# A change to a kernel

A Trainium2 kernel in raw Bass. Each change is traced through the code before it is run; then its result is given, and at the end why.

## The inputs

From the reference program:

~~~python
kernel_name = 'mk_conv_attn_hybrid_d2_conv_nchw256_r2_dcbaa4'
~~~

The reference program's inputs, by name, type and shape:

~~~text
x: float32 [4, 128, 32, 32]
L0_conv_Wq: float32 [16, 128]
L0_conv_bq: float32 [16]
L0_conv_Wk: float32 [16, 128]
L0_conv_bk: float32 [16]
L0_conv_Wv: float32 [128, 128]
L0_conv_bv: float32 [128]
L0_conv_gamma: float32 [1]
L1_attn_qkv_w: float32 [128, 2048]
L1_attn_qkv_b: float32 [2048]
L1_attn_lunchbox: float32 [128, 32]
L1_attn_proj_w: float32 [1024, 128]
L1_attn_proj_b: float32 [128]
L1_ffn_router_w: float32 [8, 128]
L1_ffn_w1: float32 [8, 341, 128]
L1_ffn_w2: float32 [8, 128, 341]
L1_ffn_w3: float32 [8, 341, 128]
~~~

## The kernel

This version passes the check below. Parts that the changes do not touch are left out, as marked.

~~~python
from contextlib import ExitStack
import concourse.bass as bass
from concourse import mybir
ALU = mybir.AluOpType
ACT = mybir.ActivationFunctionType
AX_X = mybir.AxisListType.X
F32 = mybir.dt.float32
F32R = mybir.dt.float32r
BF16 = mybir.dt.bfloat16
I32 = mybir.dt.int32
P = 128
C_IDENT = 0
C_LOW = 128
C_RANK = 129
C_BASE = 137
C_TILE = 145
FFN_MAX = 72
C_ROW = C_TILE + FFN_MAX
C_DIGIT = C_ROW + 1
C_IOTA = C_DIGIT + FFN_MAX
C_HIGH = C_IOTA + P
C_COLS = C_HIGH + 16
class Uses:
    def __init__(self, filled, drained, total, **first):
        self.filled, self.drained, self.total, self.first = filled, drained, total, first
    def before(self, i, use, n=0):
        return i * self.total + (self.first[use] + n + 1)
    def after(self, i, use, n=0):
        return i * self.total + (self.first[use] + n + 2)
    def full(self, i, use, n=0):
        return i * self.total + (self.first[use] + n + 1)
def conv_attn_moe_kernel(nc, x, cst, tri, tokid, pad_ids, wqk, bqk, wvT, bvB, gammaB, wq, bq, lunch, wvD, bvD, wp, bpB,
                         routerT, w13, w2T, out):
    IMAGES, C, N = x.shape
    TILES = N // P
    TOKENS = IMAGES * N
    DQK = 16
    STACK = 4 * DQK
    HEADS = wp.shape[1]
    EXPERTS = routerT.shape[1]
    HID2 = w13.shape[2]
    HID = HID2 // 2
    CHUNK = -(-HID // 3)
    REGION = TOKENS
    FFN_TILES = 2 * TOKENS // P + EXPERTS
    assert FFN_TILES == FFN_MAX
    RESULTS = 2 * TOKENS + 2 * EXPERTS * P
    HALVES = 2 * IMAGES
    SLOTS8 = 8
    GROUPS = FFN_TILES // SLOTS8
    assert GROUPS % 2 == 1
    AHEAD = 6
    H13 = 170
    W_A = HID2 // 2 + 1
    SLOTS = pad_ids.shape[0] * pad_ids.shape[1]
    HALF = N // 2
    VCOLS = C + 1
    ids_dram = nc.dram_tensor("ids_dram", [SLOTS, 1], I32, kind="Internal").ap()
    ln2_dram = nc.dram_tensor("ln2_dram", [TOKENS, C], F32, kind="Internal").ap()
    y_dram = nc.dram_tensor("y_dram", [RESULTS, C], F32, kind="Internal").ap()
    with ExitStack() as ctx:
        def sb(name, shape, dt=F32):
            return ctx.enter_context(nc.sbuf_tensor(name + "_sb", shape, dt))
        def psum(name, shape):
            return ctx.enter_context(nc.psum_tensor(name, shape, F32))
        def sem(name):
            return ctx.enter_context(nc.semaphore(name))
# ... lines 68 to 80 left out
        bpB_s = sb("bpB_s", [P, C])
# ... lines 82 to 101 left out
        t1 = sb("t1", [P, TILES, C])
# ... lines 103 to 107 left out
        ln1 = sb("ln1", [P, TILES, C])
        lnT = sb("lnT", [P, N])
        lnT_hi = sb("lnT_hi", [P, N], F32R)
        lnT_lo = sb("lnT_lo", [P, N], F32R)
# ... lines 112 to 163 left out
        def place(cols):
            used[0] += cols
            assert used[0] <= TILES * N
            return spare[:, used[0] - cols:used[0]]
# ... lines 168 to 184 left out
        K = TILES // 2
        A = [Uses(sem("a_filled0"), sem("a_drained0"), 6 + TILES, qk=0, xt=1, v=2, scores=3, rows=3 + TILES, ln2=4 + TILES, route=5 + TILES),
             Uses(sem("a_filled1"), sem("a_drained1"), 5 + TILES, qk=0, xt=1, v=2, scores=3, rows=3 + TILES, ln2=4 + TILES)]
        S = [Uses(sem("s_filled0"), sem("s_drained0"), K + 1 + HEADS // 2, scores=0, rank=K, weff=K + 1),
             Uses(sem("s_filled1"), sem("s_drained1"), K + HEADS // 2, scores=0, weff=K)]
        Cb = [Uses(sem("c_filled0"), sem("c_drained0"), K + 3, pv=0, ln1=K, qsum=K + 1, attn=K + 2),
              Uses(sem("c_filled1"), sem("c_drained1"), K + 2, pv=0, ln1=K, attn=K + 1)]
        def routed(bank, i, use):
            past = isinstance(i, int) and i == IMAGES - 1
            first = bank.first["ln2" if "ln2" in bank.first else "rank"]
            return i + 1, use, -first if past else 0
# ... lines 196 to 199 left out
        STACK_STEPS, MAX_STEPS, NORM_STEPS, GATE_STEPS = 3, 4, 24, 23
        LN1_STEP, SECOND_STEP, BOTH_STEP, SLOT_STEP = 8, 6, 11, 15
        LN2_STEP = (20, 24)
        G_STEP = (13, 16)
        setup, den_ready, tok_step, bias_added = sem("setup"), sem("den_ready"), sem("tok_step"), sem("bias_added")
        heads_made, weff_high, lnT_split = sem("heads_made"), sem("weff_high"), sem("lnT_split")
        MAX_BESIDE = [[0], [1], [2], [3], [4], [5], [6], [7]]
# ... lines 207 to 220 left out
        def experts_loop(eng, tile, begin=lambda group, groups: None):
            def body(first, groups):
                for j in range(groups * SLOTS8):
                    tile(first + j, j % SLOTS8, j)
            begin(0, 1)
            body(0, 1)
            for g in range((GROUPS - 3) // 2):
                begin(g * 2 + 1, 2)
                body(g * (2 * SLOTS8) + SLOTS8, 2)
            begin(GROUPS - 2, 2)
            body((GROUPS - 2) * SLOTS8, 2)
        def wait_apart(eng, s, value):
            eng.wait_ge(s, value)
            eng.sem_inc(waits_passed, 1)
        def at_least(eng, s, value):
            if not isinstance(value, int) or value > 0:
                eng.wait_ge(s, value)
        def gathered_value(t, k):
            return (t - k) * (16 // SLOTS8) + 16
# ... lines 240 to 257 left out
            def store_ln2(i):
                sp.wait_ge(norm_step, i * NORM_STEPS + NORM_STEPS)
                sp.dma_start(ln2_dram[bass.ds(i * N, N), :].rearrange("(n p) c -> p n c", p=P), ln2[:]).then_inc(ln2_stored, 16)
            def load_x(i):
                sp.wait_ge(A[1].filled, A[1].full(i - 1, "v"))
                sp.dma_start(xc[:], x[bass.ds(i, 1)].rearrange("i c n -> c (i n)")).then_inc(x_loaded, 16)
# ... lines 264 to 288 left out
        def _(pe):
            def mm(bank, lhsT, rhs, start=True, stop=True):
                return nc.tensor.matmul(bank, lhsT, rhs, start=start, stop=stop)
            def project_qk(i):
                pe.wait_ge(x_loaded, i * 16 + 16)
                for h in range(2):
                    pe.wait_ge(A[h].drained, A[h].before(i, "qk"))
                    mm(bank_a[h][:, :], wqk_s[:], xc[:, h * HALF:(h + 1) * HALF]).then_inc(A[h].filled, 1)
            def project_xt(i):
                for h in range(2):
                    pe.wait_ge(A[h].drained, A[h].before(i, "xt"))
                    for j in range(4):
                        n = 4 * h + j
                        last = nc.tensor.transpose(bank_a[h][:, j * C:(j + 1) * C], xc[:, n * P:(n + 1) * P], ident)
                    last.then_inc(A[h].filled, 1)
            def project_v(i):
                for h in range(2):
                    pe.wait_ge(A[h].drained, A[h].before(i, "v"))
                    for j in range(4):
                        n = 4 * h + j
                        last = mm(bank_a[h][:, j * C:(j + 1) * C], xc[:, n * P:(n + 1) * P], wvT_s[:])
                    last.then_inc(A[h].filled, 1)
            def scores_by_query(i, n):
                if n == 0:
                    pe.wait_ge(stack_step, i * STACK_STEPS + (STACK_STEPS + 1))
                for h in range(2):
                    pe.wait_ge(A[h].drained, A[h].before(i, "scores", n))
                    mm(bank_a[h][:, :], q_stack[0:STACK, n * P:(n + 1) * P],
                       k_stack[0:STACK, h * HALF:(h + 1) * HALF]).then_inc(A[h].filled, 1)
            def max_rows(i):
                pe.wait_ge(max_step, i * MAX_STEPS + MAX_STEPS)
                for h in range(2):
                    pe.wait_ge(A[h].drained, A[h].before(i, "rows"))
                    for j in range(4):
                        last = nc.tensor.transpose(bank_a[h][0:STACK + 2, j * P:(j + 1) * P], max_cols[:, 4 * h + j, :], ident)
                    last.then_inc(A[h].filled, 1)
            def scores_by_key(i, m):
                if m == 0:
                    for h in range(2):
                        pe.wait_ge(A[h].drained, A[h].after(i, "rows"))
                s = S[m % 2]
                pe.wait_ge(s.drained, s.before(i, "scores", m // 2))
                for h in range(2):
                    last = mm(bank_s[m % 2][:, h * HALF:(h + 1) * HALF], k_stack[:, m * P:(m + 1) * P],
                              q_stack[:, h * HALF:(h + 1) * HALF])
                last.then_inc(s.filled, 1)
            def weigh_values(i, n):
                if n == 0:
                    for s in S:
                        pe.wait_ge(s.drained, s.after(i, "scores", TILES // 2 - 1))
                c = Cb[n % 2]
                pe.wait_ge(c.drained, c.before(i, "pv", n // 2))
                for m in range(TILES):
                    last = mm(bank_c[n % 2][:, 0:VCOLS], probs[:, m, n * P:(n + 1) * P], v_ext[:, m, :],
                              start=(m == 0), stop=(m == TILES - 1))
                last.then_inc(c.filled, 1)
            def turn_half(bank, src, h):
                for j in range(4):
                    last = nc.tensor.transpose(bank[:, j * C:(j + 1) * C], src[:, 4 * h + j, :], ident)
                return last
            def turn_ln1(i, h):
                pe.wait_ge(norm_step, i * NORM_STEPS + LN1_STEP // 2 * (h + 1))
                pe.wait_ge(Cb[h].drained, Cb[h].before(i, "ln1"))
                turn_half(bank_c[h], ln1, h).then_inc(Cb[h].filled, 1)
            def head_sums(i):
                for h in range(2):
                    pe.wait_ge(Cb[h].drained, Cb[h].after(i, "ln1"))
                for hd in range(HEADS):
                    last = mm(bank_c[0][:, 2 * hd:2 * hd + 2], wq_s[:, hd * P:(hd + 1) * P], ln1_sum[:, :])
                last.then_inc(Cb[0].filled, 1)
            def head_weight(i, hd):
                pe.wait_ge(norm_step, i * NORM_STEPS + G_STEP[hd // 4])
                s = S[hd % 2]
                pe.wait_ge(s.drained, s.before(i, "weff", hd // 2))
                for h in range(2):
                    for n, (g, w) in enumerate(((g_wv_hi, wp_hi), (g_wv_hi, wp_lo), (g_wv_lo, wp_hi))):
                        last = mm(bank_s[hd % 2][:, h * HALF:(h + 1) * HALF], g[:, hd, :],
                                  w[:, 4 * h:4 * h + 4, :].rearrange("p k c -> p (k c)"), start=(n == 0), stop=(n == 2))
                last.then_inc(s.filled, 1)
            def biases(i):
                for h in range(2):
                    pe.wait_ge(Cb[h].drained, Cb[h].before(i, "attn"))
                    for hd in range(4):
                        mm(bank_c[h][:, hd * C:(hd + 1) * C], g_bv[:, 4 * h + hd:4 * h + hd + 1].broadcast_to([P, P]),
                           wp_sum[:], start=(hd == 0), stop=False)
            def linear_attention(i, h, k):
                if k == 0:
                    pe.wait_ge(lnT_split, 2 * i + 2)
                    for s in S:
                        pe.wait_ge(s.drained, s.after(i, "weff", 2 * h + 1))
                for n, (t, w) in enumerate(((lnT_hi, weff_hi), (lnT_hi, weff_lo), (lnT_lo, weff_hi))):
                    last = mm(bank_c[h][:, :], t[:, k:N:HEADS], w[:, k, 4 * h:4 * h + 4, :].rearrange("p h c -> p (h c)"),
                              start=False, stop=(k == HEADS - 1 and n == 2))
                if k == HEADS - 1:
                    last.then_inc(Cb[h].filled, 1)
            def turn_ln2(i, h):
                pe.wait_ge(norm_step, i * NORM_STEPS + LN2_STEP[h])
                pe.wait_ge(A[h].drained, A[h].before(*routed(A[h], i, "ln2")))
                turn_half(bank_a[h], ln2, h).then_inc(A[h].filled, 1)
            def route(i, h):
                if h == 0:
                    pe.wait_ge(A[0].drained, A[0].before(*routed(A[0], i, "route")))
                pe.wait_ge(A[h].drained, A[h].after(*routed(A[h], i, "ln2")))
                for n in range(4 * h, 4 * h + 4):
                    last = mm(bank_a[0][:, n * EXPERTS:(n + 1) * EXPERTS], lnT[:, n * P:(n + 1) * P], routerT_s[:])
                if h == 1:
                    last.then_inc(A[0].filled, 1)
            def rank(i):
                pe.wait_ge(gate_step, i * GATE_STEPS + BOTH_STEP)
                pe.wait_ge(S[0].drained, S[0].before(*routed(S[0], i, "rank")))
                W = TILES * EXPERTS
                flat = both[:].rearrange("p n e -> p (n e)")
                mm(bank_s[0][:, 0:W], tri_s[:, 0:P], flat, stop=False)
                for n in range(1, TILES):
                    mm(bank_s[0][:, n * EXPERTS:W], tri_s[:, P:2 * P], flat[:, 0:W - n * EXPERTS], start=False, stop=False)
                for n in range(TILES):
                    last = mm(bank_s[0][:, W:W + EXPERTS], tri_s[:, P:2 * P], both[:, n, :], start=False, stop=(n == TILES - 1))
                last.then_inc(S[0].filled, 1)
            def pass_routing():
                for bank, uses in ((A[0], 2), (A[1], 1), (S[0], 1)):
                    pe.wait_ge(bank.drained, bank.before(0, "rank" if bank is S[0] else "ln2"))
                    pe.sem_inc(bank.filled, uses)
                    pe.sem_inc(bank.drained, uses)
            def image(i, first=False, last=False):
                for n in range(TILES):
                    weigh_values(i, n)
                    if first and n == 0:
                        pass_routing()
                    if not first and n == 3:
                        for h in range(2):
                            turn_ln2(i - 1, h)
                    if not first and n == 4:
                        for h in range(2):
                            route(i - 1, h)
                if not last:
                    project_qk(i + 1)
                    project_xt(i + 1)
                if first:
                    pe.wait_ge(loaded["attn"], 16 * 7)
                    pe.wait_ge(heads_made, 5)
                turn_ln1(i, 0)
                if not first:
                    rank(i - 1)
                turn_ln1(i, 1)
                head_sums(i)
                if not last:
                    project_v(i + 1)
                for hd in range(HEADS):
                    head_weight(i, hd)
                    if not last:
                        for n in MAX_BESIDE[hd]:
                            scores_by_query(i + 1, n)
                    if hd == 3:
                        biases(i)
                    if hd >= 4:
                        for k in (2 * (hd - 4), 2 * (hd - 4) + 1):
                            linear_attention(i, 0, k)
                if not last:
                    max_rows(i + 1)
                for k in range(HEADS):
                    linear_attention(i, 1, k)
                    if not last:
                        scores_by_key(i + 1, k)
# ... lines 452 to 472 left out
            def turn_x(t, k):
                at_least(pe, x_lo_ready, t - 1)
                pe.wait_ge(gathered[k], gathered_value(t, k))
                nc.tensor.transpose(bank_a[k % 2][:, 0:P], x_rows[k], ident).then_inc(x_turned, 1)
            def hidden13(t, k, e):
                pe.wait_ge(x_lo_ready, t + 1)
                at_least(pe, hidden_ready, t - 1)
                hi, lo = x_hi[k % 2], x_lo[k % 2]
                for h, cols in enumerate((slice(0, W_A), slice(W_A, HID2))):
                    dst = bank_s[k % 2][:, H13 + cols.start:H13 + cols.stop]
                    for n, (x_part, w_part) in enumerate(((hi, w13_hi), (hi, w13_lo), (lo, w13_hi))):
                        last = mm(dst, x_part[:], w_part.rearrange("p (e h) -> p e h", h=HID2)[:, bass.ds(e, 1), cols].rearrange("p a h -> p (a h)"), start=(n == 0), stop=(n == 2))
                last.then_inc(h13_ready, 1)
            def turn_hidden(t, k):
                pe.wait_ge(hidden_ready, t + 1)
                at_least(pe, hiddenT_ready, t)
                for c in range(3):
                    last = nc.tensor.transpose(bank_c[0][0:CHUNK, c * P:(c + 1) * P], hidden[k % 2][:, c * CHUNK:(c + 1) * CHUNK], ident)
                last.then_inc(hidden_turned, 1)
            def result(t, k, e):
                pe.wait_ge(hiddenT_ready, t + 1)
                at_least(pe, y_kept, t)
                for c in range(3):
                    rows = min(CHUNK, HID - c * CHUNK)
                    last = mm(bank_c[1][:, 0:C], hiddenT[k % 2][0:rows, c, :],
                              w2_s[c][0:rows, bass.ds(e, 1), :].rearrange("p a c -> p (a c)"), start=(c == 0), stop=(c == 2))
                last.then_inc(y_ready, 1)
            def tile(t, k, j):
                hidden13(t, k, experts[j + 2])
                if not isinstance(t, int) or t + 2 < FFN_TILES:
                    turn_x(t + 2, (k + 2) % SLOTS8)
                if not isinstance(t, int) or t >= 1:
                    turn_hidden(t - 1, (k - 1) % SLOTS8)
                if not isinstance(t, int) or t >= 2:
                    result(t - 2, (k - 2) % SLOTS8, experts[j])
            experts = []
            def load_experts(group, groups):
                bits = (EXPERTS - 1).bit_length()
                numbers = nc.values_load_multi_w_load_instructions(table[0:1, bass.ds(group, groups)], engines=[mybir.EngineType.PE],
                                                                   min_val=0, max_val=EXPERTS ** (SLOTS8 + 2) - 1)[1]
                experts[:] = [(number >> (bits * j)) & (EXPERTS - 1) for n, number in enumerate(numbers)
                              for j in range(2 if n else 0, SLOTS8 + 2)]
# ... lines 515 to 540 left out
        def _(act):
            def stack_sums(i):
                for h in range(2):
                    act.wait_ge(A[h].filled, A[h].full(i, "qk"))
                    act.wait_ge(stack_step, i * STACK_STEPS + 1)
                    nc.scalar.activation(qk_sum[:, h * HALF:(h + 1) * HALF], bank_a[h][:, :], ACT.Identity,
                                         bias=vec_s[:, 0:1]).then_inc(A[h].drained, 1)
            def keep_xt(i):
                for h in range(2):
                    if not isinstance(i, int) or i > 0:
                        act.wait_ge(Cb[h].drained, Cb[h].after(i - 1, "pv", K - 1))
                    act.wait_ge(A[h].filled, A[h].full(i, "xt"))
                    nc.scalar.copy(xt[:, 4 * h:4 * h + 4, :], bank_a[h][:, :].rearrange("p (n c) -> p n c", c=C)).then_inc(A[h].drained, 1)
            def max_rows(i):
                for h in range(2):
                    act.wait_ge(A[h].filled, A[h].full(i, "rows"))
                    nc.scalar.copy(q_stack[STACK:STACK + 2, h * HALF:(h + 1) * HALF],
                                   bank_a[h][STACK:STACK + 2, :]).then_inc(A[h].drained, 1)
            def exps(i, m):
                s = S[m % 2]
                act.wait_ge(s.filled, s.full(i, "scores", m // 2))
                nc.scalar.activation(probs[:, m, :], bank_s[m % 2][:, :], ACT.Exp, scale=DQK ** -0.5).then_inc(s.drained, 1)
            def split_w13(part):
                act.wait_ge(w13_loaded, 16)
                for c in Cb:
                    act.wait_ge(c.filled, c.full(IMAGES - 1, "attn"))
                nc.scalar.copy(w13_hi[:, part], w13_raw[:, part]).then_inc(w13_parts, 1)
            def keep_ln1T(i):
                for h in range(2):
                    act.wait_ge(Cb[h].filled, Cb[h].full(i, "ln1"))
                    nc.scalar.activation(lnT[:, h * HALF:(h + 1) * HALF], bank_c[h][:, :], ACT.Identity,
                                         accum_out=ln1_sum[:, h:h + 1]).then_inc(Cb[h].drained, 1)
            def keep_weff(i):
                for hd in range(HEADS):
                    s = S[hd % 2]
                    act.wait_ge(s.filled, s.full(i, "weff", hd // 2))
                    nc.scalar.copy(weff_hi[:, :, hd, :], bank_s[hd % 2][:, :].rearrange("p (k c) -> p k c", c=C)).then_inc(weff_high, 1)
            def keep_ln2T(i, h):
                act.wait_ge(A[h].filled, A[h].full(*routed(A[h], i, "ln2")))
                nc.scalar.copy(lnT[:, h * HALF:(h + 1) * HALF], bank_a[h][:, :]).then_inc(A[h].drained, 1)
            def gate_exps(i):
                act.wait_ge(gate_step, i * GATE_STEPS + SECOND_STEP)
                nc.scalar.activation(prob[:].rearrange("p n e -> p (n e)"), logit[:].rearrange("p n e -> p (n e)"), ACT.Exp)
                nc.scalar.activation(second[:], lesser[:], ACT.Exp).then_inc(exp_ready, 1)
            def image(i, first=False, last=False):
                if not first:
                    for h in range(2):
                        keep_ln2T(i - 1, h)
                    gate_exps(i - 1)
                if not last:
                    stack_sums(i + 1)
                    keep_xt(i + 1)
                keep_ln1T(i)
                keep_weff(i)
                if not last:
                    max_rows(i + 1)
                    for m in range(TILES):
                        exps(i + 1, m)
# ... lines 599 to 612 left out
            def silu(t, k):
                act.wait_ge(h13_ready, t + 1)
                at_least(act, hidden_ready, t - 1)
                nc.scalar.activation(silu1[k % 2], bank_s[k % 2][:, H13:H13 + HID], ACT.Silu).then_inc(silu_ready, 1)
            def high_part(t, k):
                act.wait_ge(x_turned, t + 1)
                at_least(act, h13_ready, t - 1)
                nc.scalar.copy(x_hi[k % 2][:], bank_a[k % 2][:, 0:P]).then_inc(x_hi_ready, 1)
            def keep_y(t, k):
                act.wait_ge(y_ready, t + 1)
                if not isinstance(t, int) or t >= SLOTS8:
                    act.wait_ge(scattered[k], scattered_value(t, k) - 16)
                nc.scalar.copy(y_rows[k], bank_c[1][:, 0:C]).then_inc(y_kept, 1)
            def tile(t, k, j):
                silu(t, k)
                if not isinstance(t, int) or t + 2 < FFN_TILES:
                    high_part(t + 2, (k + 2) % SLOTS8)
                if not isinstance(t, int) or t >= 2:
                    keep_y(t - 2, (k - 2) % SLOTS8)
# ... lines 632 to 636 left out
            for h in range(HALVES):
                act.wait_ge(y_loaded[h], 32)
                for j in range(4):
                    last = nc.scalar.activation(y_in[:, h, 1, j, :], y_in[:, h, 1, j, :], ACT.Copy, scale=gates[:, 1, 4 * h + j:4 * h + j + 1])
                last.then_inc(y_scaled, 1)
        @block.vector
        def _(dve):
            V = nc.vector
            def step(ins, s, start, n):
                ins.then_inc(s, 1)
                dve.wait_ge(s, start + n)
            def bcast_e(ap):
                return ap.unsqueeze(2).broadcast_to([P, TILES, EXPERTS])
            def make_stacks(i):
                s0 = i * STACK_STEPS + 1
                for h in range(2):
                    dve.wait_ge(A[h].drained, A[h].after(i, "qk"))
                step(V.tensor_copy(qk_hi[:], qk_sum[:]), stack_step, s0, 1)
                for k, (dst, lo) in enumerate(((q_stack, 0), (k_stack, STACK))):
                    rows = slice(lo, lo + STACK)
                    V.scalar_tensor_tensor(out=dst[0:STACK, :], in0=qk_hi[rows, :].bitcast(F32), scalar=cst_s[rows, C_LOW:C_LOW + 1],
                                           in1=qk_sum[rows, :], op0=ALU.mult, op1=ALU.add).then_inc(stack_step, 1)
            def keep_v(i):
                for h in range(2):
                    dve.wait_ge(A[h].filled, A[h].full(i, "v"))
                    V.scalar_tensor_tensor(out=v_ext[:, 4 * h:4 * h + 4, 0:C], in0=bank_a[h][:, :].rearrange("p (n c) -> p n c", c=C),
                                           scalar=vec_s[:, 1:2], in1=gbv[:].unsqueeze(1).broadcast_to([P, 4, C]),
                                           op0=ALU.mult, op1=ALU.add).then_inc(A[h].drained, 1)
            def row_max(i, n):
                for h in range(2):
                    dve.wait_ge(A[h].filled, A[h].full(i, "scores", n))
                    V.reduce_max(row_max2[:, n, h:h + 1], bank_a[h][:, :], AX_X).then_inc(A[h].drained, 1)
            def negate_max(i):
                s0 = i * MAX_STEPS
                for h in range(2):
                    dve.wait_ge(A[h].drained, A[h].after(i, "scores", TILES - 1))
                step(V.tensor_reduce(neg_max[:], row_max2[:], AX_X, ALU.max, negate=True), max_step, s0, 1)
                step(V.tensor_copy(neg_max_hi[:], neg_max[:]), max_step, s0, 2)
                V.tensor_copy(max_cols[:, :, STACK], neg_max_hi[:].bitcast(F32)).then_inc(max_step, 1)
                V.tensor_tensor(max_cols[:, :, STACK + 1], neg_max[:], neg_max_hi[:].bitcast(F32), ALU.subtract).then_inc(max_step, 1)
            def attended(i, n):
                c = Cb[n % 2]
                dve.wait_ge(c.filled, c.full(i, "pv", n // 2))
                s0 = (i * TILES) + n
                V.reciprocal(rden[:, n:n + 1], bank_c[n % 2][:, C:VCOLS]).then_inc(den_ready, 1)
                dve.wait_ge(den_ready, s0 + 1)
                V.scalar_tensor_tensor(out=t1[:, n, :], in0=bank_c[n % 2][:, 0:C], scalar=rden[:, n:n + 1],
                                       in1=xt[:, n, :], op0=ALU.mult, op1=ALU.add).then_inc(c.drained, 1)
            def norm_vars(i, tiles, first, eps):
                wait_apart(dve, norm_step, i * NORM_STEPS + (first + 1))
                for n in range(tiles.start, tiles.stop):
                    last = V.bn_aggr(mean_var[:, n, :], stats[:, n, :])
                step(last, norm_step, i * NORM_STEPS, first + 2)
                V.tensor_scalar(var_eps[:, tiles], mean_var[:, tiles, 1], eps, None, ALU.add).then_inc(norm_step, 1)
            def normalise(i, src, dst, tiles, which):
                dve.wait_ge(rstd_ready, i * 4 + (which + 1))
                for n in range(tiles.start, tiles.stop):
                    last = V.tensor_scalar(dst[:, n, :], src(n), mean_var[:, n, 0:1], rstd[:, n:n + 1], ALU.subtract, ALU.mult)
                last.then_inc(norm_step, 1)
            def t1_stats(i, n):
                c = Cb[n % 2]
                dve.wait_ge(c.drained, c.after(i, "pv", n // 2))
                last = V.bn_stats(stats[:, n, :], t1[:, n, :])
                if n % 4 == 3:
                    last.then_inc(norm_step, 1)
            def head_weights(i):
                s0 = i * NORM_STEPS
                dve.wait_ge(Cb[0].filled, Cb[0].full(i, "qsum"))
                V.tensor_reduce(qsum[:], bank_c[0][:, 0:2 * HEADS].rearrange("p (h t) -> p h t", t=2), AX_X, ALU.add).then_inc(Cb[0].drained, 1)
                dve.wait_ge(Cb[0].drained, Cb[0].after(i, "qsum"))
                step(V.tensor_tensor(qsum[:], qsum[:], nbq[:], ALU.add), norm_step, s0, 9)
                step(V.tensor_scalar(g_head[:], qsum[:], lunch_sum[:, 0:1], None, ALU.mult), norm_step, s0, 10)
                V.tensor_tensor(g_bv[:], g_head[:], bvD_s[:], ALU.mult)
                for half in range(2):
                    hs = slice(4 * half, 4 * half + 4)
                    step(V.tensor_tensor(g_wv[:, hs], wvD_s[:, hs], g_head[:, hs].unsqueeze(2).broadcast_to([P, 4, C]), ALU.mult),
                         norm_step, s0, 11 + 3 * half)
                    step(V.tensor_copy(g_wv_hi[:, hs], g_wv[:, hs]), norm_step, s0, 12 + 3 * half)
                    V.tensor_tensor(g_wv_lo[:, hs], g_wv[:, hs], g_wv_hi[:, hs].bitcast(F32), ALU.subtract).then_inc(norm_step, 1)
            def low_weff(i, hd):
                s = S[hd % 2]
                dve.wait_ge(weff_high, i * HEADS + (hd + 1))
                V.tensor_tensor(weff_lo[:, :, hd, :], bank_s[hd % 2][:, :].rearrange("p (k c) -> p k c", c=C),
                                weff_hi[:, :, hd, :].bitcast(F32), ALU.subtract).then_inc(s.drained, 1)
            def linear_attended(i):
                dve.wait_ge(bias_added, i + 1)
                for h in range(2):
                    dve.wait_ge(Cb[h].filled, Cb[h].full(i, "attn"))
                    V.tensor_tensor(t2[:, bass.ds(i * TILES + 4 * h, 4), :], bank_c[h][:, :].rearrange("p (n c) -> p n c", c=C),
                                    t1[:, 4 * h:4 * h + 4, :], ALU.add).then_inc(Cb[h].drained, 1)
                    wait_apart(dve, Cb[h].drained, Cb[h].after(i, "attn"))
                    for n in range(4 * h, 4 * h + 4):
                        last = V.bn_stats(stats[:, n, :], t2[:, bass.ds(i * TILES + n, 1), :])
                    last.then_inc(norm_step, 1)
                    norm_vars(i, slice(4 * h, 4 * h + 4), 16 + 4 * h, 1e-5)
                    if h == 0:
                        norm2(i, 0)
            def norm2(i, h):
                if h == 0:
                    wait_apart(dve, ln2_stored, 16 * i + 16)
                normalise(i, lambda n: t2[:, bass.ds(i * TILES + n, 1), :], ln2, slice(4 * h, 4 * h + 4), 2 + h)
            mx, z, wmax, den = (small[:, k, :] for k in range(4))
            rev = cst_s[:, C_RANK:C_RANK + EXPERTS].unsqueeze(1).broadcast_to([P, TILES, EXPERTS])
            flat = "p n e -> p (n e)"
            def gate_chain(i, from_step):
                done = [from_step]
                def at(ins):
                    done[0] += 1
                    step(ins, gate_step, i * GATE_STEPS, done[0])
                return at
            def shift_logits(i):
                at = gate_chain(i, 0)
                psl = bank_a[0][:, 0:TILES * EXPERTS].rearrange("p (n e) -> p n e", e=EXPERTS)
                dve.wait_ge(A[0].filled, A[0].full(*routed(A[0], i, "route")))
                at(V.tensor_reduce(mx, psl, AX_X, ALU.max))
                V.tensor_tensor(logit[:], psl, bcast_e(mx), ALU.subtract).then_inc(A[0].drained, 1)
                dve.wait_ge(A[0].drained, A[0].after(*routed(A[0], i, "route")))
            def pick_equal_to_max(at, src, k):
                at(V.scalar_tensor_tensor(out=tie[:], in0=src, scalar=0.0, in1=rev, op0=ALU.is_equal, op1=ALU.mult))
                at(V.tensor_reduce(wmax, tie[:], AX_X, ALU.max))
                at(V.tensor_tensor(pick[:, k], tie[:], bcast_e(wmax), ALU.is_equal))
            def pick_first(i):
                at = gate_chain(i, 1)
                pick_equal_to_max(at, logit[:], 0)
                at(V.scalar_tensor_tensor(out=others[:].rearrange(flat), in0=pick[:, 0].rearrange(flat), scalar=-3.0e38,
                                          in1=logit[:].rearrange(flat), op0=ALU.mult, op1=ALU.add))
            def pick_second(i):
                at = gate_chain(i, 5)
                at(V.tensor_reduce(lesser[:], others[:], AX_X, ALU.max))
                at(V.tensor_tensor(others[:], others[:], bcast_e(lesser[:]), ALU.subtract))
                pick_equal_to_max(at, others[:], 1)
                at(V.tensor_tensor(both[:], pick[:, 0], pick[:, 1], ALU.add))
            def set_gates(i):
                at = gate_chain(i, SLOT_STEP)
                g = [gates[:, k, bass.ds(i * TILES, TILES)] for k in range(2)]
                at(V.tensor_reduce(z, prob[:], AX_X, ALU.add))
                at(V.reciprocal(z, z))
                at(V.tensor_tensor(second[:], second[:], z, ALU.mult))
                at(V.tensor_tensor(den, z, second[:], ALU.add))
                at(V.tensor_scalar(den, den, 1e-9, None, ALU.add))
                at(V.reciprocal(den, den))
                at(V.tensor_tensor(g[0], z, den, ALU.mult))
                at(V.tensor_tensor(g[1], second[:], den, ALU.mult))
            def set_slots(i):
                at = gate_chain(i, BOTH_STEP)
                W = TILES * EXPERTS
                dve.wait_ge(exp_ready, i + 1)
                dve.wait_ge(S[0].filled, S[0].full(*routed(S[0], i, "rank")))
                at(V.tensor_tensor(logit[:], bank_s[0][:, 0:W].rearrange("p (n e) -> p n e", e=EXPERTS),
                                   base[:].unsqueeze(1).broadcast_to([P, TILES, EXPERTS]), ALU.add))
                V.tensor_tensor(base[:], bank_s[0][:, W:W + EXPERTS], base[:], ALU.add).then_inc(S[0].drained, 1)
                at(V.tensor_tensor(pick[:], pick[:], logit[:].unsqueeze(1).broadcast_to([P, 2, TILES, EXPERTS]), ALU.mult))
                slot_f = small[:, 6:8, :].rearrange("p k n -> p (k n)")
                at(V.tensor_reduce(slot_f, pick[:].rearrange("p k n e -> p (k n) e"), AX_X, ALU.add))
                dve.wait_ge(tok_step, i + 1)
                at(V.tensor_copy(slots[:], slot_f))
            def image(i, first=False, last=False):
                half_a, half_b, t1_tile = slice(0, 4), slice(4, 8), lambda n: t1[:, n, :]
                for n in range(TILES):
                    attended(i, n)
                    if n >= 1:
                        t1_stats(i, n - 1)
                    if n == 1 and not first:
                        norm2(i - 1, 1)
                    if n == 4:
                        norm_vars(i, half_a, 0, 1e-5)
                    if n == 5:
                        if not first:
                            shift_logits(i - 1)
                        normalise(i, t1_tile, ln1, half_a, 0)
                    if n == 6 and not first:
                        pick_first(i - 1)
                t1_stats(i, TILES - 1)
                norm_vars(i, half_b, 4, 1e-5)
                if not first:
                    pick_second(i - 1)
                normalise(i, t1_tile, ln1, half_b, 1)
                if not last:
                    make_stacks(i + 1)
                if not first:
                    set_slots(i - 1)
                head_weights(i)
                if not last:
                    keep_v(i + 1)
                for hd in range(HEADS):
                    if not last:
                        for n in MAX_BESIDE[hd]:
                            row_max(i + 1, n)
                        if MAX_BESIDE[hd] and MAX_BESIDE[hd][-1] == TILES - 1:
                            negate_max(i + 1)
                    low_weff(i, hd)
                linear_attended(i)
                if not first and not last:
                    set_gates(i - 1)
            V.memset(max_cols[:], 0.0).then_inc(consts_made, 1)
            V.memset(v_ext[:, :, C:VCOLS], 1.0).then_inc(consts_made, 1)
            V.memset(k_stack[STACK:STACK + 2, :].bitcast(F32), 1.0).then_inc(consts_made, 1)
            for bank in (*A, *S, *Cb):
                dve.sem_inc(bank.drained, 1)
            for s, by in ((stack_step, 1), (tok_step, 1), (ln2_stored, 16)):
                dve.sem_inc(s, by)
            dve.wait_ge(loaded["wqk"], 48)
            dve.wait_ge(loaded["cst"], 32)
            dve.wait_ge(loaded["wv"], 32)
            V.tensor_scalar(gbv[:], bvB_s[:], vec_s[:, 1:2], None, ALU.mult).then_inc(consts_made, 1)
            dve.wait_ge(consts_made, 4)
            make_stacks(0)
            keep_v(0)
            for n in range(TILES):
                row_max(0, n)
# ... lines 847 to 855 left out
            dve.wait_ge(heads_made, 4)
            V.tensor_tensor(wp_lo[:], wp_raw, wp_hi[:].bitcast(F32), ALU.subtract).then_inc(heads_made, 1)
            image(0, first=True)
            for i in range(1, IMAGES - 1):
# ... lines 860 to 866 left out
            def ready_token(t, k):
                V.tensor_scalar(tok_slot[:, k:k + 1], ids[:, bass.ds(t, 1)], TOKENS - 1, None, ALU.bitwise_and).then_inc(slot_ready, 1)
            def ready_result(t, k):
                if not isinstance(t, int) or t >= SLOTS8:
                    dve.wait_ge(scattered[k], scattered_value(t, k) - 16)
                V.tensor_scalar(id_slot[:, k:k + 1], ids[:, bass.ds(t, 1)], 0, None, ALU.bitwise_or)
            marks = [0]
            def then(ins):
                marks[0] += 1
                step(ins, table_step, 0, marks[0])
            then(V.tensor_tensor(counts_before[:], base[:], cst_s[:, C_BASE:C_BASE + EXPERTS], ALU.subtract))
            W = TILES * EXPERTS
            dve.wait_ge(S[0].filled, S[0].full(*routed(S[0], IMAGES - 1, "rank")))
# ... lines 880 to 900 left out
            V.tensor_tensor(others[:], bank_s[0][:, 0:W].rearrange("p (n e) -> p n e", e=EXPERTS),
                            packed[:].unsqueeze(1).broadcast_to([P, TILES, EXPERTS]), ALU.add).then_inc(S[0].drained, 1)
            dve.wait_ge(S[0].drained, S[0].after(*routed(S[0], IMAGES - 1, "rank")))
            at(V.tensor_tensor(pick[:], pick[:], others[:].unsqueeze(1).broadcast_to([P, 2, TILES, EXPERTS]), ALU.mult))
            at(V.tensor_reduce(last_place[:, 0, :], pick[:].rearrange("p k n e -> p (k n) e"), AX_X, ALU.add))
# ... lines 906 to 914 left out
            V.tensor_tensor(of_tile[:, :, 2, :], of_tile[:, :, 0, :],
                            cst_s[:, C_HIGH:C_HIGH + 2 * TILES].unsqueeze(2).broadcast_to([P, 2 * TILES, FFN_TILES]), ALU.mult).then_inc(placed, 1)
            dve.wait_ge(exp_ready, IMAGES)
            set_gates(IMAGES - 1)
# ... lines 919 to 921 left out
            F = FFN_TILES
# ... lines 923 to 946 left out
            def low_part(t, k):
                dve.wait_ge(x_hi_ready, t + 1)
                V.tensor_tensor(x_lo[k % 2][:], bank_a[k % 2][:, 0:P], x_hi[k % 2][:].bitcast(F32), ALU.subtract).then_inc(x_lo_ready, 1)
            def multiply(t, k):
                dve.wait_ge(silu_ready, t + 1)
                at_least(dve, hidden_turned, t - 1)
                V.tensor_tensor(hidden[k % 2][:, 0:HID], silu1[k % 2], bank_s[k % 2][:, H13 + HID:H13 + HID2], ALU.mult).then_inc(hidden_ready, 1)
            def keep_hiddenT(t, k):
                dve.wait_ge(hidden_turned, t + 1)
                at_least(dve, y_ready, t - 1)
                V.tensor_copy(hiddenT[k % 2][0:CHUNK], bank_c[0][0:CHUNK, 0:3 * P].rearrange("p (k n) -> p k n", n=P)).then_inc(hiddenT_ready, 1)
            def tile(t, k, j):
                multiply(t, k)
                if not isinstance(t, int) or t + 2 < FFN_TILES:
                    low_part(t + 2, (k + 2) % SLOTS8)
                if not isinstance(t, int) or t >= 1:
                    keep_hiddenT(t - 1, (k - 1) % SLOTS8)
                if not isinstance(t, int) or t + AHEAD + 1 < FFN_TILES:
                    ready_token(t + AHEAD + 1, (k + AHEAD + 1) % SLOTS8)
                if not isinstance(t, int) or t + 1 < FFN_TILES:
                    ready_result(t + 1, (k + 1) % SLOTS8)
# ... lines 968 to 971 left out
            def add_first(h):
                dve.wait_ge(y_loaded[h], 32)
                for j in range(4):
                    n = 4 * h + j
                    last = V.scalar_tensor_tensor(out=y_in[:, h, 0, j, :], in0=y_in[:, h, 0, j, :], scalar=gates[:, 0, n:n + 1],
                                                  in1=t2[:, n, :], op0=ALU.mult, op1=ALU.add)
                last.then_inc(y_added, 1)
            def keep_out(h):
                dve.wait_ge(y_turned, h + 1)
                V.tensor_copy(y_out[h], bank_a[h % 2][:, :]).then_inc(out_kept, 1)
# ... lines 982 to 987 left out
        def _(pool):
            G = nc.gpsimd
            G.memset(minus_half[:], -0.5).then_inc(pool_made, 1)
            pool.wait_ge(pool_made, 1)
            def rstds(i, which):
                tiles, step_ready = slice(4 * (which % 2), 4 * (which % 2) + 4), (3, 7, 19, 23)[which]
                pool.wait_ge(norm_step, i * NORM_STEPS + step_ready)
                G.tensor_tensor(rstd[:, tiles], var_eps[:, tiles], minus_half[:, tiles], ALU.pow).then_inc(rstd_ready, 1)
            def scatter_ids(i):
                wait_apart(pool, gate_step, i * GATE_STEPS + SLOT_STEP)
                for k in range(2 * TILES):
                    G.indirect_dma_start(ids_dram, bass.IndirectOffsetOnAxis(ap=slots[:, k:k + 1], axis=0),
                                         tok[:, k:k + 1], None).then_inc(ids_stored, 16)
                wait_apart(pool, ids_stored, 16 * 2 * TILES * (i + 1))
                G.tensor_scalar(tok[:], tok[:], float(N), None, ALU.add).then_inc(tok_step, 1)
                pool.wait_ge(tok_step, i + 2)
            pool.wait_ge(ids_cleared, 16)
            pool.wait_ge(loaded["attn"], 16 * 7)
            pool.wait_ge(loaded["tok"], 16)
            def image(i, first=False):
                for which in range(2):
                    rstds(i, which)
                for h in range(2):
                    wait_apart(pool, Cb[h].drained, Cb[h].after(i, "ln1"))
                G.tensor_copy(lnT_hi[:], lnT[:]).then_inc(lnT_split, 1)
                pool.wait_ge(lnT_split, 2 * i + 1)
                G.tensor_tensor(lnT_lo[:], lnT[:], lnT_hi[:].bitcast(F32), ALU.subtract).then_inc(lnT_split, 1)
                G.tensor_tensor(t1[:], t1[:], bpB_s[:].unsqueeze(1).broadcast_to([P, TILES, C]), ALU.add).then_inc(bias_added, 1)
                if not first:
                    scatter_ids(i - 1)
                for which in range(2, 4):
                    rstds(i, which)
            image(0, first=True)
            for i in range(1, IMAGES):
                image(i)
            for k, part in enumerate((slice(0, 4 * HID2), slice(4 * HID2, W13))):
                pool.wait_ge(w13_parts, k + 1)
                G.tensor_tensor(w13_lo[:, part], w13_raw[:, part], w13_hi[:, part].bitcast(F32), ALU.subtract).then_inc(w13_low, 1)
            def gather(t, k):
                if not isinstance(t, int) or t >= SLOTS8:
                    pool.wait_ge(x_turned, t - (SLOTS8 - 1))
                wait_apart(pool, slot_ready, t + 1)
                G.indirect_dma_start(x_rows[k], None, ln2_dram, bass.IndirectOffsetOnAxis(ap=tok_slot[:, k:k + 1], axis=0)).then_inc(gathered[k], 16)
            def scatter(t, k):
                wait_apart(pool, y_kept, t + 1)
                G.indirect_dma_start(y_dram, bass.IndirectOffsetOnAxis(ap=id_slot[:, k:k + 1], axis=0), y_rows[k], None).then_inc(scattered[k], 16)
            def tile(t, k, j):
                if not isinstance(t, int) or t + AHEAD < FFN_TILES:
                    gather(t + AHEAD, (k + AHEAD) % SLOTS8)
                scatter(t, k)
            pool.wait_ge(ids_stored, 16 * 2 * TILES * (IMAGES - 1))
            pool.wait_ge(ln2_stored, 16 * IMAGES + 16)
            pool.wait_ge(rows_ready, 1)
            G.indirect_dma_start(ids_rows[:], None, ids_dram.rearrange("(a b) c -> a (b c)", b=P),
                                 bass.IndirectOffsetOnAxis(ap=tile_row[0:FFN_TILES, :], axis=0)).then_inc(ids_loaded, 16)
            pool.wait_ge(w13_low, 2)
            for t in range(AHEAD):
                gather(t, t)
            experts_loop(pool, tile)
def host_layout(np, ml, d):
    f = {k: np.ascontiguousarray(np.asarray(v)) for k, v in d.items()}
# ... lines 1049 to 1065 left out
    cst = np.concatenate([ident, low, np.tile(experts - e, (P, 1)), np.tile(e * tokens, (P, 1)), np.tile(np.arange(FFN_MAX), (P, 1)),
                          np.arange(P)[:, None], np.tile(float(experts) ** (np.arange(FFN_MAX) % 8), (P, 1)),
                          np.tile(np.arange(P), (P, 1)), np.tile(tok[0] // P + (images - 1) * n // P, (P, 1))], 1).astype(np.float32)
    rows = np.arange(P)
    pad = [np.tile(2 * tokens + P * k + rows, tokens // P) for k in range(experts)]
# ... lines 1071 to 1077 left out
    return {
# ... lines 1079 to 1081 left out
        "wvT": f["L0_conv_Wv"].T, "bvB": np.tile(f["L0_conv_bv"], (P, 1)), "gammaB": np.tile(f["L0_conv_gamma"], (P, 1)),
# ... lines 1083 to 1086 left out
        "bpB": np.tile(f["L1_attn_proj_b"], (P, 1)), "routerT": f["L1_ffn_router_w"].T,
# ... lines 1088 to 1090 left out
_ORDER = ["x", "cst", "tri", "tokid", "pad_ids", "wqk", "bqk", "wvT", "bvB", "gammaB", "wq", "bq", "lunch", "wvD", "bvD", "wp",
          "bpB", "routerT", "w13", "w2T"]
def kernel(**inputs):
# ... lines 1094 to 1100 left out
    for name in _ORDER:
        a = np.ascontiguousarray(layout[name])
        arrays[f"in_{name}_dram"] = a
        args.append(nc.dram_tensor(f"in_{name}_dram", a.shape, mybir.dt.from_np(a.dtype), kind="ExternalInput").ap())
    shape = inputs["x"].shape
    flat = (shape[0], shape[1], shape[2] * shape[3])
    args.append(nc.dram_tensor("out_0_dram", flat, F32, kind="ExternalOutput").ap())
# ... lines 1108 to 1111 left out
~~~

## The check

Each version is built for the chip and then run in the instruction-level simulator with its race detector on. The run must end, and the outputs must be finite and agree with the reference within bounds. A version can fail by a data race, a semaphore race, a deadlock, NaN or inf, wrong values, a read of memory that it has not written, or a refusal by the build. The simulator fills memory that was never written with NaN and refuses most reads of bytes that still belong to an earlier tile. The race detector takes semaphore waits and drains, with what follows from them, as order. Queue order serves between TensorE's matmuls and transposes, except in the row-tile case below; on another engine it does not order a compute instruction's write after an earlier compute instruction's read, whatever the distance. It also counts as data races, when nothing orders them, two engines on one PSUM bank and 32-partition quadrant, reads included; two matmuls from different row tiles of one tiling mode into one bank and quadrant; and two Pool instructions in which different Q7 cores both read or both write the same 16 partitions, the cores being counted from each operand's start partition. A wait on an engine's compute instruction covers its earlier compute instructions. Most reads of SBUF or PSUM bytes last written under another tensor's name are refused, padding included.

## Change 1, to the kernel above

~~~diff
--- before.py
+++ after.py
@@ -570,6 +570,9 @@
                     act.wait_ge(Cb[h].filled, Cb[h].full(i, "ln1"))
                     nc.scalar.activation(lnT[:, h * HALF:(h + 1) * HALF], bank_c[h][:, :], ACT.Identity,
                                          accum_out=ln1_sum[:, h:h + 1]).then_inc(Cb[h].drained, 1)
+                for h in range(2):
+                    act.wait_ge(Cb[h].drained, Cb[h].after(i, "ln1"))
+                nc.scalar.copy(lnT_hi[:], lnT[:]).then_inc(lnT_split, 1)
             def keep_weff(i):
                 for hd in range(HEADS):
                     s = S[hd % 2]
@@ -718,6 +721,11 @@
                 dve.wait_ge(weff_high, i * HEADS + (hd + 1))
                 V.tensor_tensor(weff_lo[:, :, hd, :], bank_s[hd % 2][:, :].rearrange("p (k c) -> p k c", c=C),
                                 weff_hi[:, :, hd, :].bitcast(F32), ALU.subtract).then_inc(s.drained, 1)
+            def low_lnT(i):
+                dve.wait_ge(lnT_split, 2 * i + 1)
+                V.tensor_tensor(lnT_lo[:], lnT[:], lnT_hi[:].bitcast(F32), ALU.subtract).then_inc(lnT_split, 1)
+            def add_bias(i):
+                V.tensor_tensor(t1[:], t1[:], bpB_s[:].unsqueeze(1).broadcast_to([P, TILES, C]), ALU.add).then_inc(bias_added, 1)
             def linear_attended(i):
                 dve.wait_ge(bias_added, i + 1)
                 for h in range(2):
@@ -813,8 +821,6 @@
                 normalise(i, t1_tile, ln1, half_b, 1)
                 if not last:
                     make_stacks(i + 1)
-                if not first:
-                    set_slots(i - 1)
                 head_weights(i)
                 if not last:
                     keep_v(i + 1)
@@ -825,6 +831,11 @@
                         if MAX_BESIDE[hd] and MAX_BESIDE[hd][-1] == TILES - 1:
                             negate_max(i + 1)
                     low_weff(i, hd)
+                    if hd == 0:
+                        low_lnT(i)
+                    if hd == 1 and not first:
+                        set_slots(i - 1)
+                add_bias(i)
                 linear_attended(i)
                 if not first and not last:
                     set_gates(i - 1)
@@ -1007,12 +1018,6 @@
             def image(i, first=False):
                 for which in range(2):
                     rstds(i, which)
-                for h in range(2):
-                    wait_apart(pool, Cb[h].drained, Cb[h].after(i, "ln1"))
-                G.tensor_copy(lnT_hi[:], lnT[:]).then_inc(lnT_split, 1)
-                pool.wait_ge(lnT_split, 2 * i + 1)
-                G.tensor_tensor(lnT_lo[:], lnT[:], lnT_hi[:].bitcast(F32), ALU.subtract).then_inc(lnT_split, 1)
-                G.tensor_tensor(t1[:], t1[:], bpB_s[:].unsqueeze(1).broadcast_to([P, TILES, C]), ALU.add).then_inc(bias_added, 1)
                 if not first:
                     scatter_ids(i - 1)
                 for which in range(2, 4):
~~~

### Trace

1. The hunks in order.
 - ACT `keep_ln1T`: two waits on `Cb[h].drained` are added, then a copy `lnT` to `lnT_hi` that increments `lnT_split`.
 - DVE gains `low_lnT` (writes `lnT_lo`, waits on and increments `lnT_split`) and `add_bias` (rewrites `t1` from `bpB_s`, increments `bias_added`).
 - DVE `image`: `set_slots(i - 1)` leaves its place before `head_weights(i)`.
 - DVE `image`, head loop: `low_lnT(i)` comes after `low_weff(i, 0)`, `set_slots(i - 1)` after `low_weff(i, 1)`, and `add_bias(i)` before `linear_attended(i)`.
 - Pool `image`: the waits, the two split instructions and the bias add are removed.

2. Sizes. `FFN_TILES = 2 * TOKENS // P + EXPERTS` is 72. The halves of the scores cover 4 tiles of 128 each, so N = 1024, TILES = 8 and K = 4. `linear_attention` strides by `HEADS` over N into P columns, so HEADS = 8. With 8 experts, TOKENS = 4096 and IMAGES = 4, so images 1 and 2 run with neither `first` nor `last`.

3. ACT copy. Does it read `lnT` before both activations have landed? `Cb[0]` has total 7 and `ln1=4`, so `after(0, "ln1")` is 0 + 4 + 0 + 2 = 6. The drains by then are 1 initial, 4 pv and 1 ln1, which is 6. `Cb[1]` has total 6 and gives 6 as well. For i = 1 the values are 13 and 12, again one past the count without the ln1 drain. The waits cover the ACT writes. The output is F32R in SBUF from an F32 SBUF source, a plain ScalarE copy of the kind `w13_hi` already gets.
 The old `lnT_hi` is read by PE in `linear_attention(i - 1, ...)`. The copy follows a wait on the `ln1` fill of image i, which PE issues and completes after those matmuls; the TensorE page states that matmuls complete in program order. That closes the write-after-read.

4. `low_lnT`. At i = 0 it waits for 1, then brings `lnT_split` to 2, and PE waits `2 * i + 2` = 2. At i = 2 the values are 5 and 6. Only the ACT copy can supply the odd value, because DVE's increment for the previous image precedes it: ACT's copy for i follows PE's fill of ln1 for i, and PE had waited for the even value. Increments are ordered with the waits. Both inputs and the output start at partition 0, so no quadrant hazard arises. The old `lnT_lo` readers are covered by the `attn` fill that `linear_attended(i - 1)` waited for.

5. `add_bias`. Who orders `bpB_s` for DVE? Pool had the wait `loaded["attn"], 16 * 7`. PE has the same wait in image 0 before `turn_ln1`, and DVE's `head_weights` waits for PE's later `qsum` fill, so the load is carried over. Earlier DVE reads of `t1` in `normalise` lie before several `step` waits on `norm_step` in `head_weights`, which cover them. `linear_attended` waits `bias_added` >= i + 1 before reading `t1`. This place is sound.

6. Moved `set_slots`. The line that matters inside it is `V.tensor_tensor(base[:], bank_s[0][:, W:W + EXPERTS], base[:], ALU.add).then_inc(S[0].drained, 1)`: it is the drain of the `rank` use of bank S[0]. Does anything PE must do before the new position need that drain?
 PE's order in `image(i)` is `turn_ln1(i, 0)`, `rank(i - 1)`, `turn_ln1(i, 1)`, `head_sums(i)`, `project_v(i + 1)`, then `head_weight(i, 0)`, which has `pe.wait_ge(s.drained, s.before(i, "weff", hd // 2))` with s = S[0].

7. Counting S[0], total K + 1 + 4 = 9, with `scores=0, rank=4, weff=5`.
 - Image 0: `before(0, "weff", 0)` = 0 + 5 + 0 + 1 = 6. Drains: 1 initial, 4 from `exps(0, 0/2/4/6)`, 1 from `pass_routing`, which is 6. It passes, and `set_slots` is skipped because `first` is true. The 4 weff drains bring it to 10, and the even `exps(1, m)` bring it to 14.
 - Image 1: `rank(0)` uses `routed`, giving index 1, so `before(1, "rank")` = 9 + 4 + 1 = 14. This is met, and rank fills the bank.
 - `head_weight(1, 0)`: `before(1, "weff", 0)` = 9 + 5 + 1 = 15. The count stands at 14. The fifteenth increment must be the `rank` drain of `set_slots(0)`.

8. Can DVE reach `set_slots(0)` in image 1? After `head_weights(1)` and `keep_v(2)`, the loop at hd = 0 first runs `row_max(2, 0)`, because `MAX_BESIDE[0]` is [0]. It waits `A[0].filled` for `full(2, "scores", 0)`. That fill comes from `scores_by_query(2, 0)`, which PE issues after `head_weight(1, 0)`, where PE is held at 15. So DVE stops at the first line of the loop.
 Even without it, `low_weff(1, 0)` waits `weff_high` >= 9. ACT's `keep_weff(1)` gives that only after `S[0].full(1, "weff", 0)`, which is PE's fill from the same held `head_weight(1, 0)`. `set_slots(0)` sits behind two such calls.

9. Could another increment give 15? S[0].drained is raised by `exps` on even m, by `low_weff` on even heads, by `set_slots`, by `pass_routing` in the first image and by the start-up `sem_inc`. The next `exps` are for image 2, after `scores_by_key(2, 0)`, behind PE's held instruction. `low_weff(1, 0)` is behind the same fill. `pass_routing` is not run in image 1. Lines 860 to 866 belong to DVE after the `for` header and cannot advance PE past its wait, since DVE is already stuck within `image(1)`. In the original order `set_slots(0)` preceded `head_weights(1)`, so the drain came before the loop.

10. Remaining place, Pool. `scatter_ids(0)` waits for `gate_step` at 15, which `set_slots(0)` raises, so Pool stops there too; this follows from the same cycle. The removed Pool waits leave no semaphore without an incrementer, as steps 3 to 5 show.

11. Weighing. The split of `lnT` and the bias move are ordered by `lnT_split`, `Cb[h].drained` and the chain through the `qsum` fill. The cycle in image 1 is PE at `head_weight(1, 0)` waiting for S[0].drained = 15, DVE at `row_max(2, 0)` waiting for PE, and the drain placed after it on DVE. It occurs on every schedule, with nothing found to come before it. The forecast is a run that never ends.

Verdict before the run: it deadlocks (chance of passing: 2 in 100).

### Result

The version deadlocked.

~~~text
DeadlockException: Deadlock detected!
simulate(): machine quiescent with 36 timeline(s) still parked — deadlock:
  core 0 I-6166: parked on SemWait { wait: SyncWait { sync_type: semaphore, id: 117, ant_name: Some("s_filled0"), wait_mode: sem_ge_imm, wait_value: Some(15), wait_reg: None }, receive_overhead_ns: 8 }
  core 0 I-730: parked on SemWait { wait: SyncWait { sync_type: semaphore, id: 118, ant_name: Some("s_drained0"), wait_mode: sem_ge_imm, wait_value: Some(15), wait_reg: None }, receive_overhead_ns: 29 }
[cut]
~~~

## Trying a fix

Steps 6 to 9 found this fault: PE's `s_drained0` wait for 15 is `head_weight(1, 0)`, and ACT's `s_filled0` wait for 15 is `keep_weff(1)`. `set_slots(0)` must drain the rank before the head loop; after `keep_v` it still follows `head_weights`, as the change intended.

~~~diff
--- before.py
+++ after.py
@@ -825,4 +825,6 @@
                 if not last:
                     keep_v(i + 1)
+                if not first:
+                    set_slots(i - 1)
                 for hd in range(HEADS):
                     if not last:
@@ -834,6 +836,4 @@
                     if hd == 0:
                         low_lnT(i)
-                    if hd == 1 and not first:
-                        set_slots(i - 1)
                 add_bias(i)
                 linear_attended(i)
~~~

PE issues `rank`, `head_sums` and `project_v` before the held `head_weight`, so DVE reaches `set_slots` and supplies the fifteenth drain. No count changes. The remaining risk is a race in the moved `lnT` split or bias add, which the deadlock hid from image 1 on; the fills of `ln1` and `attn` and the waits on `lnT_split` appear to order both. The left-out lines that use `waits_passed` are a small doubt. Chance of passing: 88 in 100.

The patched version passed the check.

The run confirms that the order of image 1 now ends and that the check finds no race; no run tested the `lnT` split or the bias add alone, and the patched version was not run on a chip. The patch cures the fault: the rank drain comes before the first `row_max`. It gives up a part of the change, as all of `set_slots` leaves the head loop, although only its lines up to the `base` add, which carries the rank drain, had to.

## Why change 1 failed

The rule comes from the code: a bank's drain must precede, on its engine's queue, anything that depends on the bank's next use. Before the change, `set_slots(i - 1)` stood ahead of `head_weights(i)`. Up to its drain it waited on other engines only for PE's `rank` fill, issued before the held `head_weight`, and the exponentials that ACT issues before `keep_weff(i)`; its wait on `tok_step` comes after the drain.

The same waits would hang a chip: the Trainium skill's page "Debugging Trainium Hangs" lists unsatisfiable semaphore waits as a cause.

The trace in hindsight. The forecast was right, by the real cause. Steps 6 to 8 decided it: the `rank` drain was identified, 14 was counted against a wait of 15, and DVE was followed to `row_max(2, 0)` ahead of the drain. Recounting gives the same values. Step 9's list of what raises `S[0].drained` is incomplete: the `others` add after the images also increments it. That add lies behind the stuck DVE, so the count of 14 stands.

The message settles the question of step 9, whether some other increment reaches 15: `s_drained0` stayed short of it. That the `lnT` split and the bias move are ordered is supported by the patched version, which keeps them and passed. Step 5 takes the load of `bpB_s` under `loaded["attn"]` from lines left out, and steps 7 to 9 take from such lines that the engines call `image(1)` and that ACT runs `exps(0, m)` at the start.

To carry over. When a call that drains a shared PSUM bank is moved later on its engine's queue, count the drain semaphore for the bank's next use, and check that nothing now ahead of the call waits for that use or for work queued behind it.
